# Top-K threshold search in the feed-forward routing: three levels tested per round instead of one, with the counts held in the hidden-layer PSUM banks

A Trainium2 kernel in raw Bass, reviewed for correctness before it was run.

## The reference

~~~python
import numpy as np
import jax
import jax.numpy as jnp
def _softmax(x, axis=-1):
    return jax.nn.softmax(x, axis=axis)
def _gelu(x):
    return jax.nn.gelu(x, approximate=True)
def _silu(x):
    return jax.nn.silu(x)
def _sigmoid(x):
    return jax.nn.sigmoid(x)
def _layernorm(x, axis=-1, eps=1e-05):
    m = jnp.mean(x, axis=axis, keepdims=True)
    v = jnp.var(x, axis=axis, keepdims=True)
    return (x - m) / jnp.sqrt(v + eps)
def _scatter_add(tgt, idx, src, axis=0):
    return tgt.at[idx].add(src)
def _segment_sum(src, seg, n):
    return jax.ops.segment_sum(src, seg, n)
kernel_name = 'mk_xattn_ffn_d1_seqx_r4_99e47b'
def setup_inputs(seed: int=0):
    np.random.seed(seed)
    _w = jnp.asarray
    def _rec_inputs():
        import jax
        import jax.numpy as jnp
        _rk = jax.random.key(seed)
        x = -0.0002928 + 1 * jax.random.normal(jax.random.fold_in(_rk, 1), (8, 512, 256), jnp.float32)
        _lenS = 512 - jax.random.randint(jax.random.fold_in(_rk, 7), (8,), 0, max(1, 512 // 4) + 1, jnp.int32)
        _lenS2 = 1024 - jax.random.randint(jax.random.fold_in(_rk, 8), (8,), 0, max(1, 1024 // 4) + 1, jnp.int32)
        _ctx_512P = jax.random.normal(jax.random.fold_in(_rk, 11), (8, 16, 128), jnp.float32)
        _ctx_512c = jax.random.dirichlet(jax.random.fold_in(_rk, 511), 0.3 * jnp.ones((16,), jnp.float32), (8, 1024))
        _ctx_512t = jnp.einsum('bsk,bkd->bsd', _ctx_512c, _ctx_512P)
        _ctx_512t = _ctx_512t * jax.lax.rsqrt(jnp.mean(jnp.square(_ctx_512t)) + 1e-12) * 0.953939
        ctx_512 = 0.00222621 + 0.99962 * (_ctx_512t + 0.3 * jax.random.normal(jax.random.fold_in(_rk, 611), (8, 1024, 128), jnp.float32))
        return (x, ctx_512)
    x, ctx_512 = _rec_inputs()
    def _L0_xattn_setup():
        import jax, jax.numpy as jnp
        import numpy as np
        B, T, TC, C, CC, H = (2, 512, 128, 256, 128, 16)
        D = C // H
        def _heads(t):
            b, l, _ = t.shape
            return t.reshape(b, l, H, D).transpose(0, 2, 1, 3)
        key = jax.random.key(seed)
        ks = jax.random.split(key, 18)
        w = lambda k, i, o: jax.random.normal(k, (i, o), jnp.float32) / np.sqrt(i).astype(np.float32)
        return {'x': jax.random.normal(ks[0], (B, T, C), jnp.float32), 'cross_input': jax.random.normal(ks[1], (B, TC, CC), jnp.float32), 'Wk': w(ks[2], C, C), 'bk': jnp.zeros((C,), jnp.float32), 'Wq': w(ks[3], C, C), 'bq': jnp.zeros((C,), jnp.float32), 'Wv': w(ks[4], C, C), 'bv': jnp.zeros((C,), jnp.float32), 'Wck': w(ks[5], CC, C), 'bck': jnp.zeros((C,), jnp.float32), 'Wcq': w(ks[6], C, C), 'bcq': jnp.zeros((C,), jnp.float32), 'Wcv': w(ks[7], CC, C), 'bcv': jnp.zeros((C,), jnp.float32), 'Wp': w(ks[8], C, C), 'bp': jnp.zeros((C,), jnp.float32)}
    _L0_xattn_all = _L0_xattn_setup()
    _L0_xattn_in = {k: v for k, v in _L0_xattn_all.items() if k in ('Wk', 'bk', 'Wq', 'bq', 'Wv', 'bv', 'Wck', 'bck', 'Wcq', 'bcq', 'Wcv', 'bcv', 'Wp', 'bp')}
    del _L0_xattn_all
    def _L0_ffn_setup():
        import jax, jax.numpy as jnp
        import numpy as np
        EMBED_DIM = 256
        MLP_RATIO = 4
        NUM_EXPERTS = 8
        CAPACITY = 1.0
        LN_EPS = 1e-05
        def _layernorm(y, gamma, beta):
            mu = jnp.mean(y, axis=-1, keepdims=True)
            var = jnp.mean(jnp.square(y - mu), axis=-1, keepdims=True)
            return (y - mu) * jax.lax.rsqrt(var + LN_EPS) * gamma + beta
        key = jax.random.key(seed)
        k0, k1, k2, k3, k4, k5 = jax.random.split(key, 6)
        d = EMBED_DIM
        dd = EMBED_DIM * MLP_RATIO
        n = NUM_EXPERTS
        x = jax.random.normal(k0, (4, 512, d), dtype=jnp.float32)
        gate_w = jax.random.normal(k1, (n, d), dtype=jnp.float32) * 0.02
        ln_gamma = jnp.ones((d,), dtype=jnp.float32)
        ln_beta = jnp.zeros((d,), dtype=jnp.float32)
        fc1s = jax.random.normal(k2, (n, dd, d), dtype=jnp.float32) * (1.0 / np.sqrt(d))
        b1s = jax.random.normal(k3, (n, dd), dtype=jnp.float32) * 0.02
        fc2s = jax.random.normal(k4, (n, d, dd), dtype=jnp.float32) * (1.0 / np.sqrt(dd))
        b2s = jax.random.normal(k5, (n, d), dtype=jnp.float32) * 0.02
        return {'x': x, 'gate_w': gate_w, 'ln_gamma': ln_gamma, 'ln_beta': ln_beta, 'fc1s': fc1s, 'b1s': b1s, 'fc2s': fc2s, 'b2s': b2s}
    _L0_ffn_all = _L0_ffn_setup()
    _L0_ffn_in = {k: v for k, v in _L0_ffn_all.items() if k in ('gate_w', 'ln_gamma', 'ln_beta', 'fc1s', 'b1s', 'fc2s', 'b2s')}
    del _L0_ffn_all
    return {'x': x, 'ctx_512': ctx_512, 'L0_xattn_Wk': _L0_xattn_in['Wk'], 'L0_xattn_bk': _L0_xattn_in['bk'], 'L0_xattn_Wq': _L0_xattn_in['Wq'], 'L0_xattn_bq': _L0_xattn_in['bq'], 'L0_xattn_Wv': _L0_xattn_in['Wv'], 'L0_xattn_bv': _L0_xattn_in['bv'], 'L0_xattn_Wck': _L0_xattn_in['Wck'], 'L0_xattn_bck': _L0_xattn_in['bck'], 'L0_xattn_Wcq': _L0_xattn_in['Wcq'], 'L0_xattn_bcq': _L0_xattn_in['bcq'], 'L0_xattn_Wcv': _L0_xattn_in['Wcv'], 'L0_xattn_bcv': _L0_xattn_in['bcv'], 'L0_xattn_Wp': _L0_xattn_in['Wp'], 'L0_xattn_bp': _L0_xattn_in['bp'], 'L0_ffn_gate_w': _L0_ffn_in['gate_w'], 'L0_ffn_ln_gamma': _L0_ffn_in['ln_gamma'], 'L0_ffn_ln_beta': _L0_ffn_in['ln_beta'], 'L0_ffn_fc1s': _L0_ffn_in['fc1s'], 'L0_ffn_b1s': _L0_ffn_in['b1s'], 'L0_ffn_fc2s': _L0_ffn_in['fc2s'], 'L0_ffn_b2s': _L0_ffn_in['b2s']}
def reference(x, ctx_512, L0_xattn_Wk, L0_xattn_bk, L0_xattn_Wq, L0_xattn_bq, L0_xattn_Wv, L0_xattn_bv, L0_xattn_Wck, L0_xattn_bck, L0_xattn_Wcq, L0_xattn_bcq, L0_xattn_Wcv, L0_xattn_bcv, L0_xattn_Wp, L0_xattn_bp, L0_ffn_gate_w, L0_ffn_ln_gamma, L0_ffn_ln_beta, L0_ffn_fc1s, L0_ffn_b1s, L0_ffn_fc2s, L0_ffn_b2s):
    import jax
    import jax.numpy as jnp
    def _L0_xattn_ref(x, cross_input, Wk, bk, Wq, bq, Wv, bv, Wck, bck, Wcq, bcq, Wcv, bcv, Wp, bp):
        import jax, jax.numpy as jnp
        import numpy as np
        B, T, TC, C, CC, H = (2, 512, 128, 256, 128, 16)
        D = C // H
        def _heads(t):
            b, l, _ = t.shape
            return t.reshape(b, l, H, D).transpose(0, 2, 1, 3)
        scale = np.float32(1.0 / np.sqrt(D))
        q = _heads(x @ Wq + bq)
        k = _heads(x @ Wk + bk)
        v = _heads(x @ Wv + bv)
        att = jnp.einsum('bhqd,bhkd->bhqk', q, k) * scale
        causal = jnp.tril(jnp.ones((T, T), bool))
        att = jnp.where(causal[None, None], att, -jnp.inf)
        y = jnp.einsum('bhqk,bhkd->bhqd', jax.nn.softmax(att, axis=-1), v)
        qc = _heads(x @ Wcq + bcq)
        kc = _heads(cross_input @ Wck + bck)
        vc = _heads(cross_input @ Wcv + bcv)
        attc = jnp.einsum('bhqd,bhkd->bhqk', qc, kc) * scale
        y = y + jnp.einsum('bhqk,bhkd->bhqd', jax.nn.softmax(attc, axis=-1), vc)
        y = y.transpose(0, 2, 1, 3).reshape(x.shape[0], T, C)
        return y @ Wp + bp
    def _L0_ffn_ref(x, gate_w, ln_gamma, ln_beta, fc1s, b1s, fc2s, b2s):
        import jax, jax.numpy as jnp
        import numpy as np
        EMBED_DIM = 256
        MLP_RATIO = 4
        NUM_EXPERTS = 8
        CAPACITY = 1.0
        LN_EPS = 1e-05
        def _layernorm(y, gamma, beta):
            mu = jnp.mean(y, axis=-1, keepdims=True)
            var = jnp.mean(jnp.square(y - mu), axis=-1, keepdims=True)
            return (y - mu) * jax.lax.rsqrt(var + LN_EPS) * gamma + beta
        og_shape = x.shape
        d = og_shape[-1]
        xf = x.reshape(-1, d)
        bs = xf.shape[0]
        n = gate_w.shape[0]
        k = int(bs * CAPACITY) // n
        scores = xf @ gate_w.T
        scores = (jnp.tanh(scores) + 1.0) * 0.5
        vals, idx = jax.lax.top_k(scores.T, k)
        kept_w = vals.T
        flat_idx = idx.T.reshape(-1)
        y = xf[flat_idx].reshape(k, n, d)
        y = _layernorm(y, ln_gamma, ln_beta)
        h = jnp.einsum('knd,nfd->knf', y, fc1s) + b1s
        h = jax.nn.gelu(h, approximate=True)
        o = jnp.einsum('knf,ndf->knd', h, fc2s) + b2s
        o = o * kept_w[:, :, None]
        out = xf.at[flat_idx].add(o.reshape(k * n, d))
        return out.reshape(og_shape)
    x = x + _L0_xattn_ref(_layernorm(x, axis=-1), ctx_512, L0_xattn_Wk, L0_xattn_bk, L0_xattn_Wq, L0_xattn_bq, L0_xattn_Wv, L0_xattn_bv, L0_xattn_Wck, L0_xattn_bck, L0_xattn_Wcq, L0_xattn_bcq, L0_xattn_Wcv, L0_xattn_bcv, L0_xattn_Wp, L0_xattn_bp)
    x = x + _L0_ffn_ref(_layernorm(x, axis=-1), L0_ffn_gate_w, L0_ffn_ln_gamma, L0_ffn_ln_beta, L0_ffn_fc1s, L0_ffn_b1s, L0_ffn_fc2s, L0_ffn_b2s)
    return x
_drawn_inputs = setup_inputs
def setup_inputs(seed=0):
    import zlib
    import numpy as np
    out = dict(_drawn_inputs(seed))
    spreads = {'L0_xattn_bk': (0.0, 0.8),
     'L0_xattn_bq': (0.0, 0.1),
     'L0_xattn_bv': (0.0, 0.1),
     'L0_xattn_bck': (0.0, 0.8),
     'L0_xattn_bcq': (0.0, 0.1),
     'L0_xattn_bcv': (0.0, 0.1),
     'L0_xattn_bp': (0.0, 0.1),
     'L0_ffn_ln_gamma': (1.0, 0.2),
     'L0_ffn_ln_beta': (0.0, 0.353)}
    factors = {'L0_ffn_b1s': 8.0, 'L0_ffn_b2s': 8.0}
    for name, (base, spread) in spreads.items():
        noise = np.random.default_rng([zlib.crc32(name.encode()), seed]).standard_normal(out[name].shape)
        drawn = base * np.exp(spread * noise) if base else spread * noise
        out[name] = jnp.asarray(drawn.astype(out[name].dtype))
    for name, factor in factors.items():
        out[name] = (out[name] * factor).astype(out[name].dtype)
    return out
~~~

## The kernel before

This version passed the check below.

Parts that the change does not touch are left out, as marked.

~~~python
import itertools
from contextlib import ExitStack
import concourse.bass as bass
from concourse import mybir
F32 = mybir.dt.float32
BF16 = mybir.dt.bfloat16
I32 = mybir.dt.int32
U32 = mybir.dt.uint32
ALU = mybir.AluOpType
ACT = mybir.ActivationFunctionType
AX = mybir.AxisListType
P = 128
H, D = 16, 16
UH = 4
UNITS = H // UH
HALF_H = P // D
Q_PART = (0, 0, 1, 0, 2, 1)
K_PART = (0, 1, 0, 2, 0, 1)
ROWS = len(Q_PART) * D
SHIFT_ROWS = 2
KROWS = ROWS + SHIFT_ROWS
SCALE = float(D) ** -0.5
EPS = 1e-5
NEG = -1e30
TWO_ONES = 1.0 + 0x3f80 * 2.0 ** -23
CROSS_IT = 8
ITS = 12
A_PER_IT = 4
N_A = ITS * A_PER_IT
N_EXP = 2 * ITS
# ... lines 31 to 47 left out
HALF_PIECES = ("q", "qc", "k", "kc0", "kc1")
V_PIECES = ("v", "vc0", "vc1")
PROLOGUE = (("ctxT0", 0), ("ctxT1", 0), ("y0T0", 0), ("y0T1", 0), *((n, 0) for n in HALF_PIECES),
            *((n, 0) for n in V_PIECES), ("gateT", 0),
            *((n, 1) for n in V_PIECES), *((n, 1) for n in HALF_PIECES))
ALONE = PROLOGUE.index(("qc", 1))
UNWEIGHTED = 4
PIECE_EVERY = 5
READ_LATER = 2
BANKS = 4
# ... lines 58 to 60 left out
EPILOGUE = ("out_self", "yT0", "yT1", "proj0", "proj1", "zT0", "zT1", "gate")
COL = {"q": (0, 512), "qc": (512, 1024), "k": (1024, 1536), "kc0": (1536, 2048), "kc1": (2048, 2560)}
BIAS = {"q": 0, "qc": 1, "k": 2, "kc0": 3, "kc1": 3}
Q_COLS, K_COLS = 1024, 1536
# ... lines 65 to 103 left out
_CROSS = [("cross", h, t, c) for h in range(UH) for t in range(4) for c in range(2)]
_SELF = [("self", h, t, 0) for h in range(UH) for t in range(4)]
MAX_ORDER = [m for n in range(16) for m in (_CROSS[2 * n], _CROSS[2 * n + 1], _SELF[n])]
def attention(nc, x, ctx_in, w, z_rows, out, parts_dram, shift_dram, s_all):
    B, T, C = x.shape
    TC, CC = ctx_in.shape[1:]
    KT = C // P
    NT = T // P
    NC_T = TC // P
    E = w["gate_w"].shape[0]
    assert T == 512 and C == 2 * P and CC == P and NC_T == CROSS_IT and NT + CROSS_IT == ITS
    with ExitStack() as stack:
        def sb(name, shape, dt=F32):
            return stack.enter_context(nc.sbuf_tensor(name, shape, dt))
        def ps(name, shape):
            return stack.enter_context(nc.psum_tensor(name, shape, F32))
        def sem(name):
            return stack.enter_context(nc.semaphore(name))
# ... lines 122 to 199 left out
        N_LOADS = 15
        END = piece_number(B - 1, False, True, 0, 0) + len(pieces(False, True))
# ... lines 202 to 209 left out
        FILL = 16 * 2 * len(Q_PART)
        PARTS = 16 * len(HALF_PIECES)
        LOADS = 16 * N_LOADS
# ... lines 213 to 215 left out
        def _(sp):
# ... lines 217 to 219 left out
            def load_weights():
# ... lines 221 to 224 left out
                for n, name in enumerate(("bq", "bcq", "bk", "bck")):
                    sp.dma_start(bias[:, n, :], w[name].rearrange("(t p) -> p t", p=P),
                                 allow_slow_non_contiguous=True).then_inc(weights_in, 16)
                for n, name in enumerate(("bv", "bcv")):
                    sp.dma_start(bias_v[:, n, :], w[name].rearrange("(t p) -> p t", p=P),
                                 allow_slow_non_contiguous=True).then_inc(weights_in, 16)
                sp.dma_start(bias_p[:], w["bp"].rearrange("(o c) -> o c", o=1).broadcast_to([P, C]))\
                    .then_inc(weights_in, 16)
                sp.dma_start(gate_n[:], w["gate_w"]).then_inc(weights_in, 16)
            def store_parts(hf, name, number, stacked=None):
                a, e = COL[name]
                sp.wait_ge(low_done, number)
# ... lines 237 to 543 left out
        def _(dve):
            def maximum(b, g, a):
# ... lines 546 to 553 left out
                dve.wait_ge(maxin_ready, N_A * u + a + 1)
                nc.vector.tensor_reduce(dst, bank[:, 0:n], AX.X, ALU.max).then_inc(max_done, 1)
            def finish_maxima(b, g):
                u = UNITS * b + g
                dve.wait_ge(max_done, N_A * u + N_A)
                nc.vector.tensor_reduce(row_max[:, g % 2, :, 1, :], chunk_max[:].rearrange("p (h t) c -> p h t c", h=UH),
                                        AX.X, ALU.max).then_inc(rowmax_done, 1)
            def norm_stats(which, rows, count):
                for t in range(NT):
                    st = nc.vector.bn_stats(stats[:, which, t, :], rows(t))
                st.then_inc(stats_done[which], 1)
                dve.wait_ge(stats_done[which], count)
                nc.vector.memset(dve_idle[:], 0.0)
                for t in range(NT):
                    ag = nc.vector.bn_aggr(mean_var[:, which, t, :], stats[:, which, t, :])
                ag.then_inc(mv_done[which], 1)
            def piece(name, n, b, hf, unit, k):
                bank = piece_bank(n)
                if name == "shift":
                    dve.wait_ge(shift_high, unit + 1)
                    nc.vector.scalar_tensor_tensor(
                        out=shift[:, 1, :], in0=bank[0:2 * UH * NT, 0:P], scalar=-1.0, in1=shift[:, 0, :],
                        op0=ALU.mult, op1=ALU.subtract).then_inc(freed(n)[0], 1)
                elif name in ("out_cross", "out_self"):
                    s = int(name == "out_self")
# ... lines 579 to 588 left out
                    nc.vector.tensor_tensor(y, sums[:, :, :, 0:D], rden[:, s].unsqueeze(3).broadcast_to([P, NT, UH, D]),
                                            ALU.mult).then_inc(y_part, 1)
                    dve.wait_ge(y_part, 2 * unit + s + 1)
                    nc.vector.memset(dve_idle[:], 0.0).then_inc(freed(n)[0], 1)
                elif name in ("proj0", "proj1"):
# ... lines 594 to 596 left out
                    rows = x1[:, 2 * c:2 * c + 2, :].rearrange("p t c -> p (t c)")
                    nc.vector.tensor_tensor(rows, bank[:], rows, ALU.add).then_inc(freed(n)[0], 1)
                    if c == 1:
                        dve.wait_ge(*freed(n))
# ... lines 601 to 607 left out
                elif name in COL:
# ... lines 609 to 612 left out
                    nc.vector.scalar_tensor_tensor(
                        out=rest[:, rest_place(name, hf)], in0=bank[:], scalar=bias[:, BIAS[name], hf:hf + 1],
                        in1=parts[:, 0, a:e], op0=ALU.add, op1=ALU.subtract).then_inc(freed(n)[0], 1)
            def batch(b, first, last):
                at = pieces(first, last)
# ... lines 618 to 637 left out
            dve.wait_ge(weights_in, LOADS)
            nc.vector.tensor_tensor(bias_v[:, 2, :], bias_v[:, 0, :], bias_v[:, 1, :], ALU.add).then_inc(v_bias_done, 1)
            def first_piece(n):
                name, hf = PROLOGUE[n]
# ... lines 642 to 659 left out
            for n, name in enumerate(EPILOGUE):
                piece(name, END + n, B - 1, 0, Unit(B - 1, UNITS - 1), None)
        @block.gpsimd
        def _(pool):
            idle = itertools.cycle(range(1, 17))
            def hold():
                c = next(idle)
                nc.gpsimd.tensor_tensor(pool_idle[:, c:c + 1], pool_idle[:, 0:1], pool_idle[:, 0:1], ALU.add)
            def normalize(which, dst, src, count):
                pool.wait_ge(mv_done[which], count)
                hold()
                nc.gpsimd.tensor_scalar(rstd[:, which], mean_var[:, which, :, 1], EPS, None, ALU.add)\
                    .then_inc(rstd_step[which], 1)
                pool.wait_ge(rstd_step[which], 2 * count - 1)
                nc.gpsimd.tensor_tensor(rstd[:, which], rstd[:, which], minus_half[:], ALU.pow)\
                    .then_inc(rstd_step[which], 1)
                pool.wait_ge(rstd_step[which], 2 * count)
                hold()
                for t in range(NT):
                    nz = nc.gpsimd.tensor_scalar(dst(t), src(t), mean_var[:, which, t, 0:1], rstd[:, which, t:t + 1],
                                                 ALU.subtract, ALU.mult)
                nz.then_inc(ln_done[which], 1)
            def split(name, n, hf, k):
# ... lines 683 to 687 left out
                pool.wait_ge(mid_done, k + 1)
                nc.gpsimd.tensor_tensor(parts[:, 2, a:e], src, parts[:, 1, a:e], ALU.subtract).then_inc(low_done, 1)
            def residual(n):
                pool.wait_ge(xr_in, 16 * n + 16)
                for t in range(NT):
                    xb = nc.gpsimd.tensor_tensor(x1[:, t, :], x1[:, t, :], bias_p[:], ALU.add)
                xb.then_inc(xb_done, 1)
            def second_norm(n):
                normalize(1, lambda t: z_sb[:, t, 0:C], lambda t: x1[:, t, :], n + 1)
                pool.wait_ge(ln_done[1], n + 1)
                nc.gpsimd.tensor_tensor(x1[:], x1[:], z_sb[:, :, 0:C], ALU.add).then_inc(base_done, 1)
            def add_heads(n, unit):
                g = unit_group(unit)
                y = y_sb[:, :, g * UH * D:(g + 1) * UH * D]
                pool.wait_ge(*freed(n))
                nc.gpsimd.tensor_tensor(y, y, y_add[:].rearrange("p t h d -> p t (h d)"), ALU.add).then_inc(y_done, 1)
            def mask(b, g, i):
                q0 = score_span(i)[0]
                for p in range(2):
                    pool.wait_ge(exp_done, N_EXP * (UNITS * b + g) + 2 * i + p + 1)
                    hold()
                    tile = probs[:, i % 2 * 2 + p, :, q0:q0 + P]
                    nc.gpsimd.affine_select(out=tile, in_=tile, pattern=[[0, 2], [1, P]], compare_op=ALU.is_ge,
                                            fill=0.0, base=0, channel_multiplier=-1).then_inc(mask_done, 1)
            def batch(b, first, last):
# ... lines 713 to 738 left out
                                    pattern=[[-1, P]], channel_multiplier=1).then_inc(consts, 1)
            pool.wait_ge(consts, 2)
            nc.gpsimd.affine_select(out=causal[:], in_=causal[:], compare_op=ALU.is_ge, fill=NEG,
                                    base=0, pattern=[[-1, P]], channel_multiplier=1).then_inc(consts, 1)
            nc.gpsimd.memset(v_self[:], 1.0)
            nc.gpsimd.memset(v_cross[:], 1.0).then_inc(consts, 1)
            normalize(0, lambda t: x_sb[:, t, :], lambda t: x_sb[:, t, :], 1)
            for n, (name, hf) in enumerate(PROLOGUE):
                if name in COL:
                    split(name, n, hf, 5 * hf + HALF_PIECES.index(name))
            batch(0, True, False)
            with pool.Fori(1, B - 1) as b:
                batch(b, False, False)
            batch(B - 1, False, True)
            add_heads(END, Unit(B - 1, UNITS - 1))
            residual(B - 1)
            second_norm(B - 1)
FF_PROLOGUE_ITEMS = 7
FF_ITEMS = 14
def feed_forward(nc, w, z_rows, out, s_all):
    E, F, C = w["fc1s"].shape
    NTOK = z_rows.shape[0] * z_rows.shape[1]
    W_ROW = z_rows.shape[2]
    K = NTOK // E
    TILES = NTOK // P
    KT, FT, NT = C // P, F // P, K // P
    assert C == 2 * P and K == 512
    ROUNDS = 26
    z_flat = z_rows.rearrange("b t c -> (b t) c")
    out_flat = out.rearrange("b t c -> (b t) c")
    with ExitStack() as stack:
        def sb(name, shape, dt=F32):
            return stack.enter_context(nc.sbuf_tensor(name, shape, dt))
        def ps(name, shape):
            return stack.enter_context(nc.psum_tensor(name, shape, F32))
        def sem(name):
            return stack.enter_context(nc.semaphore(name))
        w1_n = sb("w1_n", [P, FT, C]); w2_n = sb("w2_n", [P, KT, F])
        w1T = sb("w1T", [P, KT, F]); w2T = sb("w2T", [P, FT, C])
        b1_n = sb("b1_n", [E * FT, P]); b1T = sb("b1T", [P, E * FT])
        b2 = sb("b2", [P, C])
        gamma = sb("gamma", [P, KT]); beta = sb("beta", [P, KT])
        rows = sb("rows", [P, NT, W_ROW])
        y = sb("y", [P, NT, C])
        yT = sb("ff_yT", [P, KT, K])
        h = sb("h", [P, FT, K])
        o = sb("o", [P, NT, C])
        weight = sb("weight", [P, NT])
        stats = sb("ff_stats", [P, NT, 6]); mean_var = sb("ff_mv", [P, NT, 2]); rstd = sb("ff_rstd", [P, NT])
        minus_half = sb("ff_minus_half", [P, NT])
        pool_idle = sb("ff_pool_idle", [P, 17]); dve_idle = sb("ff_dve_idle", [P, 1])
        ident = sb("ff_ident", [P, P])
        ones = sb("ones", [P, P], BF16); upto = sb("upto", [P, P], BF16)
        iota = sb("iota", [P, P], BF16)
        token = sb("token", [P, 2, TILES], BF16)
        low = sb("low", [P, E]); passed = sb("passed", [P, E]); test = sb("test", [P, E])
        half = sb("half", [P, E]); side = sb("side", [P, E]); step = sb("step", [P, 1]); count = sb("count", [P, E])
        above = sb("above", [P, E, TILES], BF16); tied = sb("tied", [P, E, TILES], BF16)
        chosen = sb("chosen", [P, E, TILES], BF16)
        not_first = sb("not_first", [P, E, TILES]); scan = sb("scan", [P, E, TILES])
        place = sb("place", [P, E, TILES]); tmp = sb("tmp", [P, E, TILES])
        room = sb("room", [P, E]); thr = sb("thr", [P, E])
        e_place = sb("e_place", [P, TILES]); e_col = sb("e_col", [P, 4, TILES]); e_row = sb("e_row", [P, TILES])
        onehot = sb("onehot", [P, ONEHOTS, P], BF16)
        e_rhs = sb("e_rhs", [P, TILES, 2, NT], BF16)
        e_list = sb("e_list", [P, 2 * NT])
        index_next = sb("index_next", [P, NT], I32); index = sb("index", [P, NT], I32)
        h_ps = ps("h_ps", [P, 2, K])
        o_ps = ps("o_ps", [P, 2, 512])
        transpose_ps = ps("transpose_ps", [P, 2, 512])
        count_ps = ps("count_ps", [P, 2, E * TILES])
        list_ps = ps("list_ps", [P, 512])
        w1_in = sem("w1_in"); w2_in = sem("w2_in"); b2_in = sem("b2_in"); small_in = sem("small_in")
        consts = sem("ff_consts"); pool_set = sem("ff_pool_set")
        tested = sem("tested"); counted = sem("counted"); round_step = sem("round_step")
        route = sem("route"); route_ps = sem("route_ps")
        item_full = sem("item_full"); item_free = sem("item_free")
        list_step = sem("list_step"); onehot_ready = sem("onehot_ready"); onehot_used = sem("onehot_used")
        list_full = sem("list_full")
        rows_in = sem("rows_in"); stats_done = sem("ff_stats_done"); mv_done = sem("ff_mv_done")
        rstd_step = sem("ff_rstd_step"); y_done = sem("ff_y_done")
        expert_set = sem("expert_set")
        h_full = sem("h_full"); h_done = sem("h_done")
        o_full = sem("o_full"); o_biased = sem("o_biased"); o_done = sem("o_done")
        added = sem("added")
        block = stack.enter_context(nc.Block())
        @block.sync
        def _(sp):
            def load_w1(e):
                sp.dma_start(w1_n[:], w["fc1s"][e].rearrange("(t p) c -> p t c", p=P)).then_inc(w1_in, 16)
            def load_w2(e):
                sp.dma_start(w2_n[:], w["fc2s"][e].rearrange("(t p) f -> p t f", p=P)).then_inc(w2_in, 16)
            def load_b2(e):
                sp.dma_start(b2[:], w["b2s"][bass.ds(e, 1), :].broadcast_to([P, C])).then_inc(b2_in, 16)
            def expert(e, last):
                nxt = e + 1 if isinstance(e, int) else sp.snap(e + 1)
                if not last:
                    sp.wait_ge(item_free, FF_PROLOGUE_ITEMS - KT + FF_ITEMS * e)
                    load_w1(nxt)
                    sp.wait_ge(item_free, FF_PROLOGUE_ITEMS + FF_ITEMS * e + FT)
# ... lines 839 to 845 left out
            for name, tile in (("ln_gamma", gamma), ("ln_beta", beta)):
                sp.dma_start(tile[:], w[name].rearrange("(t p) -> p t", p=P),
                             allow_slow_non_contiguous=True).then_inc(small_in, 16)
            with sp.Fori(0, E - 1) as e:
                expert(e, False)
        @block.tensor
        def _(pe):
# ... lines 853 to 869 left out
            def item_y(n, j, e, k):
                pe.wait_ge(y_done, e + 1)
                item(n, j, [(t * P, y[:, t, k * P:(k + 1) * P]) for t in range(NT)])
            def list_products(e, tiles=range(TILES)):
                for t in tiles:
                    pe.wait_ge(onehot_ready, TILES * e + t + 1)
                    mm = pe.matmul(list_ps[:, 0:2 * NT], onehot[:, t % ONEHOTS], e_rhs[:, t].rearrange("p v c -> p (v c)"),
                                   start=t == 0, stop=t == TILES - 1)
                    mm.then_inc(onehot_used, 1)
            def expert(e, last):
                n0 = FF_PROLOGUE_ITEMS + FF_ITEMS * e
                for f in range(FT):
                    if f == 0:
                        pe.wait_ge(item_free, n0)
                    if f >= 2:
                        pe.wait_ge(h_done, FT * e + f - 1)
                    for k in range(KT):
                        mm = pe.matmul(h_ps[:, f % 2], w1T[:, k, f * P:(f + 1) * P], yT[:, k, :],
                                       start=k == 0, stop=k == KT - 1)
                    mm.then_inc(h_full, 1)
                    item_w2(n0 + f, f + 1, e, f)
                    if not last and f:
                        list_products(e + 1, list_tiles(f - 1))
                pe.wait_ge(item_free, n0 + FT)
                pe.wait_ge(h_done, FT * e + FT)
                for t in range(NT):
                    if t >= 2:
                        pe.wait_ge(o_biased, NT * e + t - 1)
                    for f in range(FT):
                        mm = pe.matmul(o_ps[:, t % 2, 0:C], h[:, f, t * P:(t + 1) * P], w2T[:, f, :],
                                       start=f == 0, stop=f == FT - 1)
                    mm.then_inc(o_full, 1)
                    if not last:
                        item_w1(n0 + FT + t, FT + t + 1, e + 1, t)
                if not last:
                    for k in range(KT):
                        item_y(n0 + FT + NT + k, FT + NT + k + 1, e + 1, k)
            pe.wait_ge(consts, 3)
            with pe.Fori(0, ROUNDS) as r:
                pe.wait_ge(tested, r + 1)
                pe.matmul(count_ps[:, 0, :], ones[:], chosen[:].rearrange("p e t -> p (e t)"),
                          start=True, stop=True).then_inc(counted, 1)
            pe.wait_ge(route, 2)
            pe.matmul(count_ps[:, 0, :], ones[:], above[:].rearrange("p e t -> p (e t)"), start=True, stop=True)\
                .then_inc(route_ps, 1)
            pe.wait_ge(route, 4)
            for n, tile in enumerate((tied, chosen)):
                flat = tile[:].rearrange("p e t -> p (e t)")
                if n:
                    pe.wait_ge(route, CHOSEN_STEP)
                pe.matmul(count_ps[:, 0, :], upto[:], flat, start=True, stop=True)
                pe.matmul(count_ps[:, 1, :], ones[:], flat, start=True, stop=True).then_inc(route_ps, 1)
            pe.wait_ge(small_in, 48)
            item(0, 0, [(0, b1_n[:])])
            for t in range(NT):
                item_w1(1 + t, 1 + t, 0, t)
            list_products(0)
            for k in range(KT):
                item_y(1 + NT + k, 1 + NT + k, 0, k)
            with pe.Fori(0, E - 1) as e:
                expert(e, False)
            expert(E - 1, True)
        @block.scalar
        def _(act):
            def expert(e):
                for f in range(FT):
                    act.wait_ge(h_full, FT * e + f + 1)
                    nc.scalar.activation(h[:, f, :], h_ps[:, f % 2], ACT.Gelu_apprx_tanh, bias=b1T[:, bass.ds(e * FT + f, 1)])\
                        .then_inc(h_done, 1)
            act.preload_act_table(ACT.Gelu_apprx_tanh)
# ... lines 940 to 943 left out
        def _(dve):
            def free_item(n, e, dst, src, scale=None):
                dve.wait_ge(item_full, n + 1)
                if scale is None:
                    nc.vector.tensor_copy(dst, src).then_inc(item_free, 1)
                else:
                    nc.vector.tensor_scalar(dst, src, *scale, ALU.mult, ALU.add).then_inc(item_free, 1)
            def item_w1(n, j, e, t):
                src = transpose_ps[:, j % 2].rearrange("p (k f) -> p k f", k=KT)
# ... lines 953 to 957 left out
            def list_head(e):
# ... lines 959 to 964 left out
                for c in range(1, NT):
                    st = nc.vector.tensor_scalar(e_col[:, c, :], e_place[:], c * P - 0.5, None, ALU.is_ge)
                st.then_inc(list_step, 1)
                dve.wait_ge(list_step, s + 2)
                nc.vector.tensor_scalar(e_col[:, 0, :], e_place[:], -0.5, None, ALU.is_ge)
                nc.vector.scalar_tensor_tensor(out=e_row[:], in0=e_col[:, 1, :], scalar=-float(P), in1=e_place[:],
                                               op0=ALU.mult, op1=ALU.add).then_inc(list_step, 1)
                for c in range(2, NT):
                    dve.wait_ge(list_step, s + c + 1)
                    nc.vector.scalar_tensor_tensor(out=e_row[:], in0=e_col[:, c, :], scalar=-float(P), in1=e_row[:],
                                                   op0=ALU.mult, op1=ALU.add).then_inc(list_step, 1)
                dve.wait_ge(list_step, s + NT + 1)
                for c in range(NT - 1):
                    st = nc.vector.tensor_tensor(e_col[:, c, :], e_col[:, c, :], e_col[:, c + 1, :], ALU.subtract)\
                        .then_inc(list_step, 1)
                    dve.wait_ge(list_step, s + NT + 2 + c)
                for v in range(2):
                    for c in range(NT):
                        st = nc.vector.tensor_tensor(e_rhs[:, :, v, c], e_col[:, c, :], token[:, v, :], ALU.mult)
                st.then_inc(list_step, 1)
                dve.wait_ge(list_step, s + 2 * NT + 1)
            def onehots(e, tiles=range(TILES)):
                for t in tiles:
                    if not (isinstance(e, int) and e == 0 and t < ONEHOTS):
                        dve.wait_ge(onehot_used, TILES * e + t - ONEHOTS + 1)
                    nc.vector.tensor_scalar(onehot[:, t % ONEHOTS], iota[:], e_row[:, t:t + 1], None, ALU.is_equal)\
                        .then_inc(onehot_ready, 1)
            def list_tail(e):
                dve.wait_ge(onehot_used, TILES * e + TILES)
                nc.vector.tensor_copy(e_list[:], list_ps[:, 0:2 * NT]).then_inc(list_full, 1)
                dve.wait_ge(list_full, 2 * e + 1)
                if not (isinstance(e, int) and e == 0):
                    dve.wait_ge(expert_set, e)
                nc.vector.scalar_tensor_tensor(out=index_next[:], in0=e_list[:, 0:NT], scalar=float(P),
                                               in1=e_list[:, NT:2 * NT], op0=ALU.mult, op1=ALU.add)\
                    .then_inc(list_full, 1)
            def norm_stats(e):
# ... lines 1002 to 1010 left out
            def normalize(e):
                dve.wait_ge(rstd_step, 2 * e + 2)
                for t in range(NT):
                    nz = nc.vector.tensor_scalar(y[:, t, :], rows[:, t, 0:C], mean_var[:, t, 0:1], rstd[:, t:t + 1],
                                                 ALU.subtract, ALU.mult)
                nz.then_inc(y_done, 1)
            def take_over(e):
# ... lines 1018 to 1023 left out
            def expert(e, last):
# ... lines 1025 to 1027 left out
                for f in range(FT):
                    item_w2(n0 + f, f + 1, e, f)
                    if not last:
                        onehots(e + 1, list_tiles(f))
                    if f == TAKE_OVER_AT:
                        take_over(e)
                    if not last and f == LIST_ITEMS:
                        list_tail(e + 1)
                for t in range(NT):
                    dve.wait_ge(o_full, NT * e + t + 1)
                    if t == 0:
                        dve.wait_ge(b2_in, 16 * e + 16)
                    nc.vector.tensor_tensor(o[:, t, :], o_ps[:, t % 2, 0:C], b2[:], ALU.add).then_inc(o_biased, 1)
                    dve.wait_ge(o_biased, NT * e + t + 1)
                    nc.vector.tensor_scalar(o[:, t, :], o[:, t, :], weight[:, t:t + 1], None, ALU.mult)\
                        .then_inc(o_done, 1)
                    if not last:
                        item_w1(n0 + FT + t, FT + t + 1, e + 1, t)
                        if t == NORM_AT:
                            norm_stats(e + 1)
                        if t == NORM_AT + 1:
                            normalize(e + 1)
                if not last:
                    for k in range(KT):
                        item_y(n0 + FT + NT + k, FT + NT + k + 1, e + 1, k)
            flat = lambda tile: tile[:].rearrange("p e t -> p (e t)")
            wide = lambda tile: tile[:].unsqueeze(2).broadcast_to([P, E, TILES])
            nc.vector.memset(low[:], 0.0)
            nc.vector.memset(passed[:], 0.0)
            nc.vector.memset(half[:], 0.5)
            nc.vector.memset(step[:], 2.0)
            nc.vector.memset(test[:], 1.0).then_inc(round_step, 1)
            with dve.Fori(0, ROUNDS) as r:
                dve.wait_ge(round_step, 4 * r + 1)
                nc.vector.tensor_tensor(chosen[:], s_all[:], wide(test), ALU.is_ge).then_inc(tested, 1)
                nc.vector.tensor_tensor(low[:], low[:], passed[:], ALU.max)
                nc.vector.tensor_scalar(step[:], step[:], 0.5, None, ALU.mult).then_inc(round_step, 1)
                dve.wait_ge(counted, r + 1)
                nc.vector.tensor_reduce(count[:], count_ps[:, 0, :].rearrange("p (e t) -> p e t", e=E), AX.X, ALU.add)\
                    .then_inc(round_step, 1)
                dve.wait_ge(round_step, 4 * r + 3)
                nc.vector.scalar_tensor_tensor(out=side[:], in0=count[:], scalar=K - 0.5, in1=half[:],
                                               op0=ALU.is_ge, op1=ALU.subtract)
                nc.vector.scalar_tensor_tensor(out=passed[:], in0=count[:], scalar=K - 0.5, in1=test[:],
                                               op0=ALU.is_ge, op1=ALU.mult).then_inc(round_step, 1)
                dve.wait_ge(round_step, 4 * r + 4)
                nc.vector.scalar_tensor_tensor(out=test[:], in0=side[:], scalar=step[:, 0:1], in1=test[:],
                                               op0=ALU.mult, op1=ALU.add).then_inc(round_step, 1)
            nc.vector.tensor_tensor(thr[:], low[:], passed[:], ALU.max).then_inc(route, 1)
            dve.wait_ge(route, 1)
            nc.vector.tensor_tensor(above[:], s_all[:], wide(thr), ALU.is_gt).then_inc(route, 1)
            nc.vector.tensor_tensor(tied[:], s_all[:], wide(thr), ALU.is_equal).then_inc(route, 1)
            dve.wait_ge(route_ps, 1)
            nc.vector.tensor_reduce(count[:], count_ps[:, 0, :].rearrange("p (e t) -> p e t", e=E), AX.X, ALU.add)\
                .then_inc(route, 1)
            dve.wait_ge(route, 4)
            nc.vector.tensor_scalar(room[:], count[:], -1.0, float(K), ALU.mult, ALU.add).then_inc(route, 1)
            nc.vector.memset(not_first[:], 1.0).then_inc(route, 1)
            dve.wait_ge(route, 6)
            nc.vector.memset(not_first[:, :, 0:1], 0.0).then_inc(route, 1)
            dve.wait_ge(route, 7)
            def ranks(step, n):
                dve.wait_ge(route_ps, n)
                nc.vector.tensor_tensor_scan(flat(scan), flat(not_first), count_ps[:, 1, :], 0.0, ALU.mult, ALU.add)\
                    .then_inc(route, 1)
                dve.wait_ge(route, step + 1)
                nc.vector.tensor_tensor(flat(tmp), flat(scan), count_ps[:, 1, :], ALU.subtract).then_inc(route, 1)
                dve.wait_ge(route, step + 2)
                nc.vector.tensor_tensor(flat(place), flat(tmp), count_ps[:, 0, :], ALU.add).then_inc(route, 1)
                dve.wait_ge(route, step + 3)
            ranks(7, 2)
            nc.vector.tensor_tensor(tmp[:], place[:], wide(room), ALU.is_le).then_inc(route, 1)
            dve.wait_ge(route, 11)
            nc.vector.tensor_tensor(tmp[:], tmp[:], tied[:], ALU.mult).then_inc(route, 1)
            dve.wait_ge(route, 12)
            nc.vector.tensor_tensor(chosen[:], tmp[:], above[:], ALU.add).then_inc(route, 1)
            ranks(CHOSEN_STEP, 3)
            nc.vector.tensor_tensor(tmp[:], place[:], chosen[:], ALU.mult).then_inc(route, 1)
            dve.wait_ge(route, 17)
            nc.vector.tensor_scalar(place[:], tmp[:], -1.0, None, ALU.add).then_inc(route, 1)
            dve.wait_ge(route, 18)
            dve.wait_ge(consts, 3)
            dve.wait_ge(item_full, 1)
# ... lines 1111 to 1122 left out
            with dve.Fori(1, E - 1) as e:
                expert(e, False)
            expert(E - 1, True)
        @block.gpsimd
        def _(pool):
            idle = itertools.cycle(range(1, 17))
            def hold():
                c = next(idle)
                nc.gpsimd.tensor_tensor(pool_idle[:, c:c + 1], pool_idle[:, 0:1], pool_idle[:, 0:1], ALU.add)
            def gather(e):
                pool.wait_ge(list_full, 2 * e + 2)
# ... lines 1134 to 1136 left out
                for t in range(NT):
                    pool.indirect_dma_start(
                        out=rows[:, t, :], out_offset=None, in_=z_flat,
                        in_offset=bass.IndirectOffsetOnAxis(ap=index_next[:, t:t + 1].bitcast(U32), axis=0))\
                        .then_inc(rows_in, 16)
            def reciprocal_deviation(e):
                pool.wait_ge(mv_done, e + 1)
                hold()
                nc.gpsimd.tensor_scalar(rstd[:], mean_var[:, :, 1], EPS, None, ALU.add).then_inc(rstd_step, 1)
                pool.wait_ge(rstd_step, 2 * e + 1)
                nc.gpsimd.tensor_tensor(rstd[:], rstd[:], minus_half[:], ALU.pow).then_inc(rstd_step, 1)
            def scatter(e):
                for t in range(NT):
                    pool.wait_ge(o_done, NT * e + t + 1)
                    hold()
                    pool.indirect_dma_start(
                        out=out_flat, out_offset=bass.IndirectOffsetOnAxis(ap=index[:, t:t + 1].bitcast(U32), axis=0),
                        in_=o[:, t, :], in_offset=None, compute_op=ALU.add).then_inc(added, 16)
            nc.gpsimd.memset(ident[:], 0.0)
            nc.gpsimd.memset(ones[:], 1.0)
            nc.gpsimd.memset(upto[:], 1.0)
            nc.gpsimd.memset(minus_half[:], -0.5)
            nc.gpsimd.memset(pool_idle[:], 0.0).then_inc(pool_set, 1)
            pool.wait_ge(pool_set, 1)
            nc.gpsimd.affine_select(out=ident[:], in_=ident[:], compare_op=ALU.not_equal, fill=1.0, base=0,
                                    pattern=[[-1, P]], channel_multiplier=1).then_inc(consts, 1)
            nc.gpsimd.affine_select(out=upto[:], in_=upto[:], compare_op=ALU.is_ge, fill=0.0, base=0,
                                    pattern=[[1, P]], channel_multiplier=-1).then_inc(consts, 1)
            nc.gpsimd.iota(iota[:], pattern=[[1, P]], base=0, channel_multiplier=0, allow_small_or_imprecise_dtypes=True)
            nc.gpsimd.iota(token[:, 0, :], pattern=[[1, TILES]], base=0, channel_multiplier=0,
                           allow_small_or_imprecise_dtypes=True)
            nc.gpsimd.iota(token[:, 1, :], pattern=[[0, TILES]], base=0, channel_multiplier=1,
                           allow_small_or_imprecise_dtypes=True).then_inc(consts, 1)
            gather(0)
            reciprocal_deviation(0)
# ... lines 1172 to 1177 left out
CHOSEN_STEP = 13
ONEHOTS = 12
LIST_ITEMS = 6
TAKE_OVER_AT = 4
NORM_AT = 1
# ... lines 1183 to 1185 left out
LIST_STEPS = 2 * 4 + 1
def kernel(**inputs):
# ... lines 1188 to 1192 left out
    for name in inputs:
        a = np.ascontiguousarray(inputs[name])
        arrays[f"in_{name}"] = a
        ins[name] = nc.dram_tensor(f"in_{name}", a.shape, mybir.dt.from_np(a.dtype), kind="ExternalInput").ap()
# ... lines 1197 to 1199 left out
    out = nc.dram_tensor("out", shape, F32, kind="ExternalOutput").ap()
# ... lines 1201 to 1203 left out
def program(nc, x, ctx_in, w, out, z_rows=None):
    B, T, C = x.shape
    E = w["gate_w"].shape[0]
    if z_rows is None:
        z_rows = nc.dram_tensor("z_rows", (B, T, C + E), F32).ap()
    parts_dram = nc.dram_tensor("parts_dram", (2, 3, P, Q_COLS + K_COLS), BF16).ap()
    shift_dram = nc.dram_tensor("shift_dram", (2, SHIFT_ROWS, UH * Q_COLS), BF16).ap()
    with nc.sbuf_tensor("s_all", [P, E, B * T // P], F32) as s_all:
# ... lines 1212 to 1214 left out
~~~

## The change

The per-expert search for the K-th largest gate score is turned from a bisection of 26 rounds into a four-way search of 13 rounds. Each round compares all scores with three equally spaced levels, sums the hits over partitions with two ones-matmuls into the still unused `h_ps` banks, and keeps the highest level that at least K tokens reach. A level 0 with a constant count of K carries the current lower bound, so one maximum gives the new bound. The final resolution is unchanged and there are half as many round trips between the Vector and Tensor engines.

~~~diff
--- before.py
+++ after.py
@@ -762,9 +762,10 @@
     K = NTOK // E
     TILES = NTOK // P
     KT, FT, NT = C // P, F // P, K // P
     assert C == 2 * P and K == 512
-    ROUNDS = 26
+    TESTS = 3
+    ROUNDS = 13
     z_flat = z_rows.rearrange("b t c -> (b t) c")
     out_flat = out.rearrange("b t c -> (b t) c")
     with ExitStack() as stack:
         def sb(name, shape, dt=F32):
@@ -790,10 +791,12 @@
         ident = sb("ff_ident", [P, P])
         ones = sb("ones", [P, P], BF16); upto = sb("upto", [P, P], BF16)
         iota = sb("iota", [P, P], BF16)
         token = sb("token", [P, 2, TILES], BF16)
-        low = sb("low", [P, E]); passed = sb("passed", [P, E]); test = sb("test", [P, E])
-        half = sb("half", [P, E]); side = sb("side", [P, E]); step = sb("step", [P, 1]); count = sb("count", [P, E])
+        low = sb("low", [P, E]); levels = sb("levels", [P, 1 + TESTS, E]); steps = sb("steps", [P, 1 + TESTS, E])
+        counts = sb("counts", [P, 1 + TESTS, E]); passed = sb("passed", [P, 1 + TESTS, E])
+        reached = sb("reached", [P, TESTS, E, TILES], BF16)
+        count = sb("count", [P, E])
         above = sb("above", [P, E, TILES], BF16); tied = sb("tied", [P, E, TILES], BF16)
         chosen = sb("chosen", [P, E, TILES], BF16)
         not_first = sb("not_first", [P, E, TILES]); scan = sb("scan", [P, E, TILES])
         place = sb("place", [P, E, TILES]); tmp = sb("tmp", [P, E, TILES])
@@ -807,8 +810,10 @@
         o_ps = ps("o_ps", [P, 2, 512])
         transpose_ps = ps("transpose_ps", [P, 2, 512])
         count_ps = ps("count_ps", [P, 2, E * TILES])
         list_ps = ps("list_ps", [P, 512])
+        BANK = 512
+        reached_ps = h_ps[:].rearrange("p b n -> p (b n)")[:, 0:TESTS * E * TILES]
         w1_in = sem("w1_in"); w2_in = sem("w2_in"); b2_in = sem("b2_in"); small_in = sem("small_in")
         consts = sem("ff_consts"); pool_set = sem("ff_pool_set")
         tested = sem("tested"); counted = sem("counted"); round_step = sem("round_step")
         route = sem("route"); route_ps = sem("route_ps")
@@ -906,10 +911,11 @@
                         item_y(n0 + FT + NT + k, FT + NT + k + 1, e + 1, k)
             pe.wait_ge(consts, 3)
             with pe.Fori(0, ROUNDS) as r:
                 pe.wait_ge(tested, r + 1)
-                pe.matmul(count_ps[:, 0, :], ones[:], chosen[:].rearrange("p e t -> p (e t)"),
-                          start=True, stop=True).then_inc(counted, 1)
+                flat = reached[:].rearrange("p n e t -> p (n e t)")
+                pe.matmul(reached_ps[:, 0:BANK], ones[:], flat[:, 0:BANK], start=True, stop=True)
+                pe.matmul(reached_ps[:, BANK:], ones[:], flat[:, BANK:], start=True, stop=True).then_inc(counted, 1)
             pe.wait_ge(route, 2)
             pe.matmul(count_ps[:, 0, :], ones[:], above[:].rearrange("p e t -> p (e t)"), start=True, stop=True)\
                 .then_inc(route_ps, 1)
             pe.wait_ge(route, 4)
@@ -1051,30 +1057,35 @@
                     for k in range(KT):
                         item_y(n0 + FT + NT + k, FT + NT + k + 1, e + 1, k)
             flat = lambda tile: tile[:].rearrange("p e t -> p (e t)")
             wide = lambda tile: tile[:].unsqueeze(2).broadcast_to([P, E, TILES])
-            nc.vector.memset(low[:], 0.0)
-            nc.vector.memset(passed[:], 0.0)
-            nc.vector.memset(half[:], 0.5)
-            nc.vector.memset(step[:], 2.0)
-            nc.vector.memset(test[:], 1.0).then_inc(round_step, 1)
+            nc.vector.memset(levels[:, 0, :], 0.0)
+            nc.vector.memset(counts[:, 0, :], float(K))
+            for n in range(TESTS + 1):
+                nc.vector.memset(steps[:, n, :], 0.5 * n)
+            for n in range(1, TESTS + 1):
+                init = nc.vector.memset(levels[:, n, :], 0.5 * n)
+            init.then_inc(round_step, 1)
             with dve.Fori(0, ROUNDS) as r:
                 dve.wait_ge(round_step, 4 * r + 1)
-                nc.vector.tensor_tensor(chosen[:], s_all[:], wide(test), ALU.is_ge).then_inc(tested, 1)
-                nc.vector.tensor_tensor(low[:], low[:], passed[:], ALU.max)
-                nc.vector.tensor_scalar(step[:], step[:], 0.5, None, ALU.mult).then_inc(round_step, 1)
+                nc.vector.tensor_tensor(reached[:], s_all[:].unsqueeze(1).broadcast_to([P, TESTS, E, TILES]),
+                                        levels[:, 1:, :].unsqueeze(3).broadcast_to([P, TESTS, E, TILES]), ALU.is_ge)\
+                    .then_inc(tested, 1)
+                nc.vector.tensor_scalar(steps[:], steps[:], 0.25, None, ALU.mult)
                 dve.wait_ge(counted, r + 1)
-                nc.vector.tensor_reduce(count[:], count_ps[:, 0, :].rearrange("p (e t) -> p e t", e=E), AX.X, ALU.add)\
+                nc.vector.tensor_reduce(counts[:, 1:, :].rearrange("p n e -> p (n e)"),
+                                        reached_ps.rearrange("p (n t) -> p n t", t=TILES), AX.X, ALU.add)\
                     .then_inc(round_step, 1)
+                dve.wait_ge(round_step, 4 * r + 2)
+                nc.vector.scalar_tensor_tensor(out=passed[:], in0=counts[:], scalar=K - 0.5, in1=levels[:],
+                                               op0=ALU.is_ge, op1=ALU.mult).then_inc(round_step, 1)
                 dve.wait_ge(round_step, 4 * r + 3)
-                nc.vector.scalar_tensor_tensor(out=side[:], in0=count[:], scalar=K - 0.5, in1=half[:],
-                                               op0=ALU.is_ge, op1=ALU.subtract)
-                nc.vector.scalar_tensor_tensor(out=passed[:], in0=count[:], scalar=K - 0.5, in1=test[:],
-                                               op0=ALU.is_ge, op1=ALU.mult).then_inc(round_step, 1)
+                nc.vector.tensor_reduce(low[:], passed[:].rearrange("p n e -> p e n"), AX.X, ALU.max)\
+                    .then_inc(round_step, 1)
                 dve.wait_ge(round_step, 4 * r + 4)
-                nc.vector.scalar_tensor_tensor(out=test[:], in0=side[:], scalar=step[:, 0:1], in1=test[:],
-                                               op0=ALU.mult, op1=ALU.add).then_inc(round_step, 1)
-            nc.vector.tensor_tensor(thr[:], low[:], passed[:], ALU.max).then_inc(route, 1)
+                nc.vector.tensor_tensor(levels[:], low[:].unsqueeze(1).broadcast_to([P, 1 + TESTS, E]), steps[:],
+                                        ALU.add).then_inc(round_step, 1)
+            nc.vector.tensor_copy(thr[:], low[:]).then_inc(route, 1)
             dve.wait_ge(route, 1)
             nc.vector.tensor_tensor(above[:], s_all[:], wide(thr), ALU.is_gt).then_inc(route, 1)
             nc.vector.tensor_tensor(tied[:], s_all[:], wide(thr), ALU.is_equal).then_inc(route, 1)
             dve.wait_ge(route_ps, 1)
~~~

## The check

The check is the build for the chip, then a run in the instruction-level simulator with its race detector on. The run must end, and the outputs must be finite and agree with the reference within bounds. The ways it can end:

A. it passes
B. a data race: two accesses to the same memory (SBUF, PSUM or DRAM) that nothing orders, a PSUM bank conflict among them
C. a semaphore race: a wait that different increments can meet, or an increment or clear that is not ordered with a wait and can change what the wait sees
D. deadlock or hang: instructions wait on each other for ever, whether the build finds the cycle, the simulator stops, or the run times out
E. NaN or inf turns up in an output or on the way
F. wrong values: finite, but they differ from the reference by more than the check allows
G. a read of memory that was never written or still holds another tile's data, or an access out of bounds
H. the build refuses the kernel: no space, an operand or instruction that the hardware rules do not allow, or a check of the builder such as low-precision accumulation
I. the chip stops the program with an error

## The review, before the run

Sizes: E=8, TILES=32, K=512, so `reached` has 3·8·32 = 768 columns.

**Borrowed PSUM.** `reached_ps` is the first 768 of the 1024 columns of `h_ps`, which is [P, 2, 512], two banks. The matmuls write columns 0:512 (bank 0) and 512:768 (bank 1), so neither crosses a bank, and each has `start=True` in its own bank. The PSUM total stays at eight banks. The Tensor engine next writes `h_ps` in `expert(0)`, after `pe.wait_ge(route, 2)`. Those increments follow the last count reduction in the Vector engine's waited chain. Attention's use of the same banks is behind the block boundary.

**`reached`, `tested`, `counted`.** The comparison increments `tested` once per trip, and the Tensor engine waits for r+1. The second matmul increments `counted`. Matmuls complete in order, so it covers the first one, as the existing pair ending in `route_ps` already assumes. The Vector engine waits `counted` r+1 before the reduction, so it cannot overwrite `reached` in trip r+1 while trip r's matmul reads it. `reached_ps` is rewritten only after `tested` r+2, which lies behind the reduction through `round_step`.

**`round_step`.** The initial memset gives 1. Each trip increments for counts (4r+2), `passed` (4r+3), `low` (4r+4) and `levels` (4r+5). The waits are 4r+1, 4r+2, 4r+3 and 4r+4, and the next trip waits 4r+5. Every wait has one producer, and the final value is 53.

**`steps`** is scaled in place with no increment. The later reduction on the same in-order engine increments, and the wait for 4r+2 covers it before `levels` reads `steps`. The read of `steps` by the `levels` add is finished at 4r+5, before the next scaling. The uncounted initial memsets are covered by `init` in the same way.

**After the loop**, `tensor_copy(thr[:], low[:])` reads `low`, whose last write was waited for at 4r+4. The last `levels` write has no later reader.

**Uninitialised reads.** `counts[:, 0, :]` is set to 512 and rows 1 to 3 are written before `passed` reads them. `low` and `passed` are fully written before use. The shown code keeps no reference to `half`, `side`, `step` or `test` as tiles.

**Shapes.** The comparison has three free dimensions with zero steps, as does the existing `rden[:, s].unsqueeze(3).broadcast_to(...)` multiply. `counts[:, 1:, :]` is contiguous, so it flattens to 24, matching [P, 24, 32]. That reduction reads across two banks in one instruction; the Trainium skill (Advanced Engine Details and Errata) says trn2 allows it. `"p n e -> p e n"` reduces over the four levels. The extra SBUF is about 2 KiB on roughly 80 KiB.

**Numerics, the place that deserves least trust.** Levels start at 0, 0.5, 1.0 and 1.5, and `steps` falls to 0.125n before the first update. Trip r therefore tests at spacing 0.5·4^-r, and trip 12 at 2^-25. The old search ended at 2^-25 as well.

The `tied` test needs `thr` to equal a score exactly. For a threshold in [1, 2), one fp32 step is 2^-23. Trip 11 tests at that spacing, and in trip 12 `low` + n·2^-25 rounds to `low` or to `low` + 2^-23. The latter is a level that has already failed, or trip 11's upper limit.

For a threshold in [0.5, 1), n=2 tests the missing 2^-24 point exactly, and n=3 rounds to that point or to an already failed one. Rounding therefore cannot lift `low` past the K-th score. Level 0 has count 512 ≥ 511.5, so `passed` always keeps the old bound, and all levels are non-negative, so a failed level's zero never wins wrongly.

The counts are sums of 0/1 bf16 values in fp32, at most 4096, hence exact.

Chances: A 93%, B 1.5%, C 0.5%, D 0.5%, E 0.5%, F 2%, G 0.5%, H 1%, I 0.5%.

Forecast: A

## The result

The version passed the check.

## Which parts matter

Each of these was run through the same check:

- the change without its part at lines 910 to 911 (from `pe.matmul(count_ps[:, 0, :], ones[:], chosen[:].rearrange("p e t -> p `) of the kernel before: read memory that it had not written, or went out of bounds ("RuntimeError: Attempt to read data for sbuf tensor chosen (id: 86) accessed memory that's potentially conflicting with /   - k_stack (line 117, ")

## Why

**The two ends of the count changed together.** The Vector engine now writes its comparison into `reached`, and the Tensor engine sums `reached`. The run without the part at lines 910 to 911 kept the old matmul over `chosen`. In the new code `chosen` is first written after the loop, so that run stopped with "Attempt to read data for sbuf tensor chosen (id: 86) accessed memory that's potentially conflicting with /   - k_stack (line 117, ". The `tested` and `counted` increments would still have matched, yet no write to `chosen` came first. This is the only slip below that was run.

**PSUM space and bank use.** `h_ps` takes two banks, `o_ps` two, `transpose_ps` two, `count_ps` one and `list_ps` one: eight in all. The 768 new columns need two banks, so a tile of their own would have made ten (not run). `reached_ps` borrows `h_ps` instead. The matmuls on `reached_ps[:, 0:BANK]` and `reached_ps[:, BANK:]` write 512 and 256 columns, each inside one bank. One matmul over all 768 would have broken the limit of one bank per matmul (not run).

**Giving the banks back.** The Tensor engine reaches `expert(0)` only after `pe.wait_ge(route, 2)`. The second `route` increment comes from `above`. That instruction follows the copy into `thr`, which follows the last trip's waits for its count reduction. No hidden-layer product can therefore overwrite a count still being read.

**Reuse inside the loop.** The second matmul increments `counted`, and `dve.wait_ge(counted, r + 1)` stands before the reduction. Matmuls complete in order, so that one increment covers both. It also shows that `reached` has been consumed before the next comparison overwrites it. With the increment on the first matmul, the reduction could have read bank 1 too early (not run).

**Semaphore counts.** `round_step` starts at 1 from `init` and gains four per trip, from `counts`, `passed`, `low` and `levels`. The waits at 4r+1 to 4r+4 each name the increment just before, and 13 trips end at 53. The scaling of `steps` has no increment. A later counted instruction on the same in-order engine covers it, as the old loop did for `low`.

**Values.** `steps` holds 0.5n and is scaled by 0.25 before use, so trip r tests at spacing 0.5·4^-r. Trip 12 tests at 2^-25, the spacing at which the old loop ended. Row 0 of `counts` is fixed at 512, above K - 0.5, so the old bound is always among the candidates.

For a threshold in [0.5, 1), one fp32 step is 2^-24. In trip 12, `low` + 2·2^-25 is exactly the missing point. The odd offsets round to a neighbouring value, and the count is taken at the rounded value, so `low` only ever takes a level that at least K scores reach. With 12 trips the spacing would have stopped at 2^-23. `thr` could then have stopped one fp32 step below the K-th score. `tied` would not have held that score, and scores equal to it could have pushed `above` past K (not run).

**What is not settled.** Only one part was left out in a run, and it touches the matmuls alone. The pass covers one set of inputs. Whether thirteen wider rounds take less time is not shown.

## On a chip

The count reduction reads two PSUM banks in one Vector instruction; the Trainium skill, in Advanced Engine Details and Errata, says trn2 allows this, but no chip run is shown. The simulator pass gives no timing from hardware. It also does not test on silicon that a later instruction's increment covers the uncounted write of `steps`, an order that rests on the code and on the Vector queue being in order.

## The review in hindsight

The forecast of A was right. The deciding steps were the count of `round_step` ("Every wait has one producer, and the final value is 53"), the bank arithmetic for the borrowed `h_ps`, and tracing its release to `pe.wait_ge(route, 2)`.

It also worked the last trip in fp32 steps instead of trusting that 13 four-way rounds equal 26 halvings.

One real gap is harmless here. The numerics cover thresholds in [1, 2) and [0.5, 1) without showing that the threshold lies there. At spacing 2^-25 the search is exact down to 0.25. Below that, fp32 is finer, and for arbitrary fp32 scores `tied` could miss. The reference's scores are `(jnp.tanh(scores) + 1.0) * 0.5` and 512 of 4096 are kept. That suggests a threshold above 0.5, but the review did not say so. The old loop ended at the same spacing, so the change added no risk on this point.

## What to carry to other kernels

When a change moves a producer to a new buffer, check that every consumer moved with it; here the old matmul left on `chosen` read a tile that nothing had yet written. When it borrows a PSUM tile, count the columns per bank, and follow the first later writer back to a wait that covers the last borrowed read. When it alters a search's step, write out the spacing of the last trip and compare it with the fp32 step at the value being sought.
